# A change to a kernel

A Trainium2 kernel in raw Bass. Each change is traced through the code before it is run; then its result is given, and at the end why.

## The inputs

From the reference program:

~~~python
kernel_name = 'mk_prb_d1_jaxref_r8_002e7b'
_drawn_inputs = setup_inputs
def setup_inputs(seed: int=0):
    np.random.seed(seed)
    _w = jnp.asarray
    def _L0_attn_setup():
        import jax, jax.numpy as jnp
        import numpy as np
        D_MODEL = 512
        N_Q = 32
        N_KV = 8
        HD = 128
        SLIDE = 64
        def _gqa_swa_attention(q, k, v, slide):
            B, Hq, N, D = q.shape
            Hkv = k.shape[1]
            G = Hq // Hkv
            qg = q.reshape(B, Hkv, G, N, D)
            scale = 1.0 / jnp.sqrt(jnp.asarray(D, q.dtype))
            s = jnp.einsum('bhgnd,bhmd->bhgnm', qg, k) * scale
            i = jnp.arange(N)[:, None]
            j = jnp.arange(N)[None, :]
            mask = j <= i
            if slide > 0:
                mask = mask & (i - j < slide)
            s = jnp.where(mask[None, None, None], s, jnp.asarray(-jnp.inf, s.dtype))
            p = jax.nn.softmax(s, axis=-1)
            o = jnp.einsum('bhgnm,bhmd->bhgnd', p, v)
            return o.reshape(B, Hq, N, D)
        key = jax.random.key(seed)
        ks = jax.random.split(key, 5)
        std = 0.01
        x = jax.random.normal(ks[0], (2, 256, D_MODEL), dtype=jnp.float32)
        wq = jax.random.normal(ks[1], (N_Q * HD, D_MODEL), dtype=jnp.float32) * std
        wk = jax.random.normal(ks[2], (N_KV * HD, D_MODEL), dtype=jnp.float32) * std
        wv = jax.random.normal(ks[3], (N_KV * HD, D_MODEL), dtype=jnp.float32) * std
        wo = jax.random.normal(ks[4], (D_MODEL, N_Q * HD), dtype=jnp.float32) * std
        return {'x': x, 'wq': wq, 'wk': wk, 'wv': wv, 'wo': wo}
    _L0_attn_in = _L0_attn_setup()
    def _L0_ffn_setup():
        import jax, jax.numpy as jnp
        import numpy as np
        TOP_K = 2
        key = jax.random.key(seed)
        k0, k1, k2 = jax.random.split(key, 3)
        B, S, D, H, E = (4, 256, 512, 512, 8)
        sc = 1.0 / np.sqrt(D).astype(np.float32)
        x = jax.random.normal(k0, (B, S, D), dtype=jnp.float32)
        W_gate = jax.random.normal(k1, (D, E), dtype=jnp.float32) * sc
        b_gate = jnp.zeros((E,), dtype=jnp.float32)
        W_e = jax.random.normal(k2, (E, D, H), dtype=jnp.float32) * sc
        b_e = jnp.zeros((E, H), dtype=jnp.float32)
        return {'x': x, 'W_gate': W_gate, 'b_gate': b_gate, 'W_e': W_e, 'b_e': b_e}
    _L0_ffn_in = _L0_ffn_setup()
    _d = {'L0_attn_x': _L0_attn_in['x'], 'L0_attn_wq': _L0_attn_in['wq'], 'L0_attn_wk': _L0_attn_in['wk'], 'L0_attn_wv': _L0_attn_in['wv'], 'L0_attn_wo': _L0_attn_in['wo'], 'L0_ffn_W_gate': _L0_ffn_in['W_gate'], 'L0_ffn_b_gate': _L0_ffn_in['b_gate'], 'L0_ffn_W_e': _L0_ffn_in['W_e'], 'L0_ffn_b_e': _L0_ffn_in['b_e']}
    _x0 = _d['L0_attn_x']
    _d['L0_attn_x'] = jax.random.normal(jax.random.fold_in(jax.random.key(seed), 1), (2, 512, 512), dtype=_x0.dtype)
    del _x0
    return _d
def setup_inputs(seed=0):
    import zlib
    import numpy as np
    out = dict(_drawn_inputs(seed))
    spreads = {'L0_ffn_b_gate': (0.0, 0.1), 'L0_ffn_b_e': (0.0, 0.1)}
    factors = {'L0_attn_wq': 8.0, 'L0_attn_wk': 8.0, 'L0_attn_wv': 3.003, 'L0_attn_wo': 2.969}
    for name, (base, spread) in spreads.items():
        noise = np.random.default_rng([zlib.crc32(name.encode()), seed]).standard_normal(out[name].shape)
        drawn = base * np.exp(spread * noise) if base else spread * noise
        out[name] = jnp.asarray(drawn.astype(out[name].dtype))
    for name, factor in factors.items():
        out[name] = (out[name] * factor).astype(out[name].dtype)
    return out
~~~

## The kernel

This version passes the check below. Parts that the changes do not touch are left out, as marked.

~~~python
import concourse.bass as bass
from concourse import mybir
from contextlib import ExitStack
P = 128
NB, NTOK, DM = 2, 512, 512
ROWS = NB * NTOK
T = ROWS // P
TB = NTOK // P
KC = DM // P
HD = 128
HG = 4
G = 8
E = 8
W = 64
NJ = NTOK // W
KCOLS = W + NTOK
MT = 2 * ROWS // P + E - 1
MP = -(-MT // G)
ML = MT - (G - 1) * MP
NEG = -3.0e38
EPS = 1e-5
ITEM = [("k", 0), ("v", 0), ("t", 0), ("q", 0), ("q", 1), ("q", 2), ("q", 3)]
NI = len(ITEM)
HI_COUNT = [sum(k != "v" for k, _ in ITEM[:i + 1]) for i in range(NI)]
NH = HI_COUNT[-1]
STEPS = T + 2
ITEMS = {0: [(1, 2), (1, 3)], 1: [(1, 4), (1, 5)], 3: [(1, 6)],
         5: [(2, 0), (2, 1)], 6: [(2, 2), (2, 3)], 7: [(2, 4)], 8: [(2, 5), (2, 6)], 9: [(3, 0), (3, 1)]}
ITEM_AHEAD = (0, 1)
OUT_AHEAD = (0, 1)
X_EARLY = (1,)
Y_AHEAD = (2,)
X_STEP = {1: 0, 3: 1, 5: 2}
Y_STEP = {2: 0, 4: 1, 7: 2}
XG_BUF = [0, 1, 0]
CHUNKS = ["e0a", "e0b", "o0", "o1", "e1a", "e1b", "kv", "q0", "q1", "e2a", "e2b"]
SLOT = {"e0a": 0, "e0b": 1, "o0": 2, "o1": 3, "e1a": 0, "e1b": 1, "kv": 2, "q0": 3, "q1": 0, "e2a": 1, "e2b": 2}
FIRST = ["kv", "q0", "q1"]
NC, NF = len(CHUNKS), len(FIRST)
SUM_FIRST = [6, 7]
WARM = 40
FREE = 1
def chunks_of(last):
    return [c for c in CHUNKS if not (last and (c in FIRST or c in ("e2a", "e2b")))]
def tile_at(steps, step, last):
    c = steps.get(step)
    return None if c is None or (last and c >= ML) else c
def split_count(g, name, last=False):
    return NF + g * NC + chunks_of(last).index(name) + 1
def arrived(g, name, last=False):
    slot = SLOT[name]
    ahead = sum(SLOT[c] == slot for c in FIRST)
    a_pass = sum(SLOT[c] == slot for c in CHUNKS)
    order = chunks_of(last)
    return 16 * ahead + g * (16 * a_pass) + 16 * sum(SLOT[c] == slot for c in order[:order.index(name) + 1])
def build(nc, x, wq, wkv, wo, wg, bg, we, be, out):
    fp32, f32r, bf16 = mybir.dt.float32, mybir.dt.float32r, mybir.dt.bfloat16
    u32, i32 = mybir.dt.uint32, mybir.dt.int32
    ALU = mybir.AluOpType
    ACT = mybir.ActivationFunctionType
    AX = mybir.AxisListType
    SCALE = float(HD) ** -0.5
    xn_rows = nc.dram_tensor("xn_rows", (ROWS + P, DM), fp32, kind="Internal").ap()
    y_rows = nc.dram_tensor("y_rows", (ROWS + P, DM), fp32, kind="Internal").ap()
    NZ = 3
    ctx = ExitStack()
    with ctx:
        def sb(name, shape, dt=fp32):
            return ctx.enter_context(nc.sbuf_tensor(name, shape, dt))
        def pair(name, shape):
            return sb(name + "_hi", shape, f32r), sb(name + "_lo", shape, f32r)
        def sem(name):
            return ctx.enter_context(nc.semaphore(name))
        xT = pair("xT", [P, KC, ROWS])
        w_kv = pair("w_kv", [P, 2, KC, P])
        w_q = pair("w_q", [P, HG, KC, P])
        w_o = pair("w_o", [P, HG, DM])
        w_e = pair("w_e", [P, KC, DM])
        stage = sb("stage", [P, 4, 1024])
        kT_both = sb("kT", [P, 2, NB, KCOLS], f32r)
        kT = kT_both[:, 0, :, :], kT_both[:, 1, :, :]
        vT = sb("vT", [P, NTOK])
        v_both = sb("v", [P, NB, 2, TB, 2, HD], f32r)
        v = v_both[:, :, 0, :, :, :], v_both[:, :, 1, :, :, :]
        qT = pair("qT", [P, NB, NJ, HG, W])
        ring = sb("ring", [P, 4, DM])
        pr = ring[:, 0:2, :].rearrange("p b (c n) -> p b c n", c=4)
        xg = ring[:, 2:4, :]
        pT = pair("pT", [P, 2, HG, W])
        oT = pair("oT", [P, HG, P])
        xgT = pair("xgT", [P, KC, P])
        acc = sb("acc", [P, T, DM])
        y = sb("y", [P, DM])
        be_b = sb("be_b", [P, DM])
        ident = sb("ident", [P, P])
        mask = sb("mask", [P, 2, P])
        nmax = sb("nmax", [P, 2, 4])
        rsum = sb("rsum", [P, 2, 4])
        rinv = sb("rinv", [P, 4])
        carry = sb("carry", [P, 3 * MP + 1])
        stats = be_b[:, 192:240].rearrange("p (t n) -> p t n", n=6)
        mv = sb("mv", [P, T, 2])
        ve, sd, rs, tmp = (sb(n, [P, T]) for n in ("ve", "sd", "rs", "tmp"))
        wg_f = be_b[:, 320:352].rearrange("p (k e) -> p k e", e=E)
        bg_b = sb("bg_b", [P, E])
        fold = sb("fold", [P, E])
        below = sb("below", [P, P], bf16)
        ones = sb("ones", [P, P], bf16)
        member = sb("member", [P, T, E], bf16)
        iota_e = sb("iota_e", [P, E])
        iota_t = sb("iota_t", [P, MT])
        steps = sb("steps", [P, 8])
        before = be_b[:, 256:320].rearrange("p (e f) -> p e f", f=E)
        lg = be_b[:, 0:64].rearrange("p (t e) -> p t e", e=E)
        top = be_b[:, 64:128].rearrange("p (t n) -> p t n", n=8)
        topi = be_b[:, 128:192].bitcast(u32).rearrange("p (t n) -> p t n", n=8)
        topf = sb("topf", [P, T, 2])
        tiles_e, tile0, tile1 = (sb(n, [P, E]) for n in ("tiles_e", "tile0", "tile1"))
        expert_f = sb("expert_f", [P, MT])
        expert = sb("expert", [P, MT], i32)
        rank, rtile, rfull, pos, in_tile, off = (sb(n, [P, 2 * T]) for n in
                                                 ("rank", "rtile", "rfull", "pos", "in_tile", "off"))
        base_t = sb("base_t", [P, 2 * T])
        lane = sb("lane", [P, 1])
        lane_rows = sb("lane_rows", [P, 1])
        slot_token = sb("slot_token", [P, MT], u32)
        idx = [sb(f"idx{c}", [P, 1], u32) for c in range(MP)]
        scratch = ring[:, :, :].rearrange("p b n -> p (b n)")
        is_top = scratch[:, 0:128].rearrange("p (a e) -> p a e", e=E)
        prod = scratch[:, 128:256].rearrange("p (a e) -> p a e", e=E)
        cmp_q = scratch[:, 256:368].rearrange("p (a j) -> p a j", j=7)
        cmp_n = scratch[:, 384:448].rearrange("p (e j) -> p e j", j=8)
        prod_e = scratch[:, 448:512].rearrange("p (e f) -> p e f", f=E)
        cmp_t = scratch[:, 512:512 + MT * E].rearrange("p (i e) -> p i e", e=E)
        prod2 = scratch[:, 704:832].rearrange("p (a e) -> p a e", e=E)
        is_tile = scratch[:, 1024:1024 + 2 * T * MT].rearrange("p (a i) -> p a i", i=MT)
        row_parts = scratch[:, 1408:1408 + 2 * T * MT].bitcast(bf16).rearrange("p (a h i) -> p a h i", h=2, i=MT)
        iota_p = be_b[:, 352:352 + P]
        is_lane = stage[:, 1, :].bitcast(bf16).rearrange("p (a n) -> p a n", n=P)
        lgT = stage[:, 1, :]
        y_in = stage[:, :, :].rearrange("p s (t n) -> p (s t) n", n=DM)
        def bank(name):
            return ctx.enter_context(nc.psum_tensor(name, [P, 512], fp32))
        p_item = [bank("p_item0"), bank("p_item1")]
        p_scores = ctx.enter_context(nc.psum_tensor("p_scores", [P, 4, 2, P], fp32))
        p_main, p_small = p_scores[:, :, 0, :], p_scores[:, :, 1, :]
        p_logit = [p_scores[:, 2 * h:2 * h + 2, :, :].rearrange("p a b n -> p (a b n)") for h in range(2)]
        p_pt, p_o, p_out, p_y = bank("p_pt"), bank("p_o"), bank("p_out"), bank("p_y")
        p_ln = [p_pt, p_o, p_y, p_out]
        x_in = [sem(f"x_in{i}") for i in range(T)]
        small_in = sem("small_in")
        w_in = [sem(f"w_in{i}") for i in range(4)]
        w_hi, w_split = sem("w_hi"), sem("w_split")
        be_in = sem("be_in")
        consts, wg_done, pool_chain, dve_chain = sem("consts"), sem("wg_done"), sem("pool_chain"), sem("dve_chain")
        ident_made = sem("ident_made")
        cleared = sem("cleared")
        ln_var, ln_sd, ln_xn = sem("ln_var"), sem("ln_sd"), sem("ln_xn")
        ln_t, ln_hi, ln_lo = sem("ln_t"), sem("ln_hi"), sem("ln_lo")
        xn_kept = [sem(f"xn_kept{i}") for i in range(4)]
        pad_kept = sem("pad_kept")
        lgT_mm, lgT_out, lg_mm, lg_read = sem("lgT_mm"), sem("lgT_out"), sem("lg_mm"), sem("lg_read")
        member_done, rank_mm, routed = sem("member_done"), sem("rank_mm"), sem("routed")
        tiles_done, lanes_done, table_mm, table_done = sem("tiles_done"), sem("lanes_done"), sem("table_mm"), sem("table_done")
        v_shifted = sem("v_shifted")
        item_mm, item_hi, item_out = sem("item_mm"), sem("item_hi"), sem("item_out")
        s_mm, s_masked, s_read, s_max = sem("s_mm"), sem("s_masked"), sem("s_read"), sem("s_max")
        p_exp, p_inv, p_norm = sem("p_exp"), sem("p_inv"), sem("p_norm")
        pt_mm, pt_hi, pt_lo = sem("pt_mm"), sem("pt_hi"), sem("pt_lo")
        o_mm, o_hi, o_lo = sem("o_mm"), sem("o_hi"), sem("o_lo")
        out_mm, out_acc = sem("out_mm"), sem("out_acc")
        idx_done = sem("idx_done")
        xg_in = [sem("xg_in0"), sem("xg_in1")]
        x_mm, x_hi, x_lo = sem("x_mm"), sem("x_hi"), sem("x_lo")
        y_mm, y_bias, y_relu = sem("y_mm"), sem("y_bias"), sem("y_relu")
        y_added = sem("y_added")
        summed, stored = sem("summed"), sem("stored")
        def F(a):
            return a.bitcast(fp32)
        def nth(g, half, i):
            return g * (2 * NI) + half * NI + i
        def items_in(step, last):
            return [(half, i) for half, i in ITEMS.get(step, []) if half == 1 or not last]
        def unit(g, u):
            return FREE + g * T + u
        def tile(g, c):
            return FREE + g * MP + c
        block = ctx.enter_context(nc.Block())
        @block.sync
        def _(sp):
            att = {"kv": lambda g: wkv[g, :, :], "q0": lambda g: wq[g, :, 0:1024], "q1": lambda g: wq[g, :, 1024:2048],
                   "o0": lambda g: wo[g, :, 0:1024], "o1": lambda g: wo[g, :, 1024:2048]}
            for t in range(T):
                sp.dma_start(acc[:, t, :], x[t * P:(t + 1) * P, :]).then_inc(x_in[t], 16)
                if t == TB - 1:
                    sp.dma_start(stage[:, SLOT["kv"], :], att["kv"](0)).then_inc(w_in[SLOT["kv"]], 16)
            sp.dma_start(wg_f[:, :, :], wg.rearrange("(k p) e -> p k e", p=P)).then_inc(small_in, 16)
            sp.dma_start(bg_b[:, :], bg.partition_broadcast(P)).then_inc(small_in, 16)
            for c in FIRST[1:]:
                sp.dma_start(stage[:, SLOT[c], :], att[c](0)).then_inc(w_in[SLOT[c]], 16)
            sp.wait_ge(cleared, 1)
            sp.dma_start(xn_rows[ROWS:ROWS + P, :], y[:, :]).then_inc(pad_kept, 16)
            for t in range(T):
                sp.wait_ge(ln_xn, t + 1)
                sp.dma_start(xn_rows[t * P:(t + 1) * P, :], ring[:, t % 4, :]).then_inc(xn_kept[t % 4], 16)
            def shift_v(g, half):
                b = half % 2
                sp.wait_ge(item_out, nth(g, half, 2) + 1)
                blocks = F(v_both)[:, b, :, :, :, :].rearrange("p h c o d -> p (h c) o d")
                sp.dma_start(blocks[W:P, :, 0, :], blocks[0:W, :, 1, :]).then_inc(v_shifted, 16)
                for h in range(2):
                    c = h * TB
                    sp.dma_start(blocks[0:W, c + 1:c + TB, 0, :], blocks[W:P, c:c + TB - 1, 1, :]).then_inc(v_shifted, 16)
            sp.wait_ge(consts, 1)
            shift_v(0, 0)
            sp.wait_ge(routed, 1)
            sp.wait_ge(table_mm, 1)
            def a_pass(g, last):
                order = chunks_of(last)
                for n, name in enumerate(order):
                    s = SLOT[name]
                    prev = [c for c in order[:n] if SLOT[c] == s]
                    sp.wait_ge(w_split, split_count(g, prev[-1], last) if prev else NF + g * NC)
                    if name[0] == "e":
                        c, half = int(name[1]), "ab".index(name[2])
                        if half == 0:
                            e = sp.value_load(expert[0:1, bass.ds(g * MP + c, 1)], min_val=0, max_val=E - 1)
                        src = we[bass.ds(e, 1), :, half * 1024:(half + 1) * 1024].rearrange("o p n -> (o p) n")
                        sp.dma_start(stage[:, s, :], src).then_inc(w_in[s], 16)
                        if half == 1:
                            sp.wait_ge(y_bias, tile(g, c))
                            sp.dma_start(be_b[:, :], be[bass.ds(e, 1), :].rearrange("o n -> (o n)").partition_broadcast(P)
                                         ).then_inc(be_in, 16)
                    else:
                        sp.dma_start(stage[:, s, :], att[name](g + 1 if name in FIRST else g)).then_inc(w_in[s], 16)
                    if name == "e1a":
                        shift_v(g, 1)
                if not last:
                    shift_v(g, 2)
            with sp.Fori(0, G - 1) as g:
                a_pass(g, False)
            a_pass(G - 1, True)
            sp.wait_ge(y_added, 16 * (NZ + MT))
            sp.wait_ge(w_split, split_count(G - 1, "e1b", True))
            for t in range(T):
                sp.dma_start(y_in[:, t, :], y_rows[t * P:(t + 1) * P, :]).then_inc(x_in[t], 16)
            for t in range(T):
                sp.wait_ge(summed, T if t in SUM_FIRST else len(SUM_FIRST) + t + 1)
                sp.wait_ge(out_acc, unit(G - 1, t + 1))
                sp.dma_start(out[t * P:(t + 1) * P, :], acc[:, t, :]).then_inc(stored, 16)
            sp.wait_ge(stored, 16 * T)
        @block.gpsimd
        def _(pool):
            pool.sem_inc(idx_done, FREE)
            chain = [0]
            def link(ins):
                chain[0] += 1
                ins.then_inc(pool_chain, 1)
                pool.wait_ge(pool_chain, chain[0])
            def select(a, op, fill, base, pattern, mult):
                link(nc.gpsimd.affine_select(out=a, in_=a, compare_op=op, fill=fill, base=base,
                                             pattern=pattern, channel_multiplier=mult))
            def iota(a, pattern, base, mult):
                nc.gpsimd.iota(a, pattern=pattern, base=base, channel_multiplier=mult,
                               allow_small_or_imprecise_dtypes=True)
            link(nc.gpsimd.memset(ident[:, :], 0.0))
            nc.gpsimd.affine_select(out=ident[:, :], in_=ident[:, :], compare_op=ALU.not_equal, fill=1.0, base=0,
                                    pattern=[[-1, P]], channel_multiplier=1).then_inc(ident_made, 1)
            nc.gpsimd.memset(y[:, :], 0.0)
            iota(lane[:, :], [[0, 1]], 0, 1)
            iota(lane_rows[:, :], [[0, 1]], ROWS, 1)
            iota(base_t[:, :], [[P, T], [0, 2]], -ROWS, 0)
            iota(iota_p, [[1, P]], 0, 0)
            link(nc.gpsimd.memset(fold[:, :], 0.0))
            select(fold[:, :], ALU.not_equal, 1.0, 0, [[-1, E]], 1)
            select(fold[:, :], ALU.not_equal, 1.0, -E, [[-1, E]], 1)
            nc.gpsimd.memset(F(xgT[0])[:, :, :], 0.0).then_inc(cleared, 1)
            for b in range(NB):
                nc.gpsimd.memset(F(kT[0])[:, b, 0:W], 0.0)
                nc.gpsimd.memset(F(kT[1])[:, b, 0:W], 0.0)
                nc.gpsimd.memset(F(v_both)[0:W, b, :, 0, 0, :], 0.0)
            iota(iota_e[:, :], [[1, E]], 0, 0)
            iota(iota_t[:, :], [[1, MT]], 0, 0)
            iota(steps[:, :], [[P, 8]], 0, 0)
            link(nc.gpsimd.memset(ones[:, :], 1.0))
            link(nc.gpsimd.memset(below[:, :], 1.0))
            select(below[:, :], ALU.is_gt, 0.0, 0, [[1, P]], -1)
            link(nc.gpsimd.memset(before[:, :, :], 1.0))
            select(before[:, :, :], ALU.is_gt, 0.0, 0, [[1, E], [-1, E]], 0)
            nc.gpsimd.tensor_tensor(carry[:, 0:1], iota_e[:, 0:1], iota_e[:, 0:1], ALU.add).then_inc(consts, 1)
            carried = [0]
            halves = {"kv": [h[:, :, :, :].rearrange("p a k m -> p (a k m)") for h in w_kv]}
            for n in range(2):
                halves[f"q{n}"] = [h[:, 2 * n:2 * n + 2, :, :].rearrange("p a k m -> p (a k m)") for h in w_q]
                halves[f"o{n}"] = [h[:, 2 * n:2 * n + 2, :].rearrange("p k m -> p (k m)") for h in w_o]
                for c in range(MP):
                    halves[f"e{c}{'ab'[n]}"] = [h[:, 2 * n:2 * n + 2, :].rearrange("p k m -> p (k m)") for h in w_e]
            def lo(name, count):
                pool.wait_ge(w_hi, count)
                hi_ap, lo_ap = halves[name]
                nc.gpsimd.tensor_tensor(lo_ap, stage[:, SLOT[name], :], F(hi_ap), ALU.subtract).then_inc(w_split, 1)
            def held():
                carried[0] = carried[0] % (3 * MP) + 1
                n = carried[0]
                nc.gpsimd.tensor_tensor(carry[:, n:n + 1], iota_e[:, 0:1], iota_e[:, 0:1], ALU.add)
# ... lines 306 to 332 left out
            def gather(g, c):
                pool.wait_ge(y_added, 16 * (NZ - MP + 1) + g * (16 * MP) + 16 * c)
                pool.wait_ge(x_mm, tile(g, 0) if c < 2 else tile(g, 1))
                held()
                nc.gpsimd.tensor_copy(idx[c][:, :], slot_token[:, bass.ds(g * MP + c, 1)]).then_inc(idx_done, 1)
                pool.wait_ge(idx_done, tile(g, c) + 1)
                held()
                nc.gpsimd.indirect_dma_start(xg[:, XG_BUF[c], :], None, xn_rows,
                                             bass.IndirectOffsetOnAxis(ap=idx[c][:, 0:1], axis=0)
                                             ).then_inc(xg_in[XG_BUF[c]], 16)
            def add(g, c):
                pool.wait_ge(y_relu, tile(g, c) + 1)
                pool.wait_ge(y_added, 16 * NZ + g * (16 * MP) + 16 * c)
                held()
                nc.gpsimd.indirect_dma_start(y_rows, bass.IndirectOffsetOnAxis(ap=idx[c][:, 0:1], axis=0),
                                             y[:, :], None, compute_op=ALU.add).then_inc(y_added, 16)
            def a_pass(g, last):
                gather(g, 0)
                gather(g, 1)
                for name in ("e0a", "e0b", "o0", "o1"):
                    lo(name, split_count(g, name, last))
                add(g, 0)
                for name in ("e1a", "e1b"):
                    lo(name, split_count(g, name, last))
                if not last:
                    gather(g, 2)
                if not last:
                    for name in FIRST:
                        lo(name, split_count(g, name))
                add(g, 1)
                if not last:
                    for name in ("e2a", "e2b"):
                        lo(name, split_count(g, name, last))
                    add(g, 2)
            with pool.Fori(0, G - 1) as g:
                a_pass(g, False)
            a_pass(G - 1, True)
            for t in SUM_FIRST + [t for t in range(T) if t not in SUM_FIRST]:
                pool.wait_ge(x_in[t], 32)
                pool.wait_ge(out_acc, unit(G - 2, t + 1) if t in SUM_FIRST else unit(G - 1, t + 1))
                nc.gpsimd.tensor_tensor(acc[:, t, :], acc[:, t, :], y_in[:, t, :], ALU.add).then_inc(summed, 1)
        @block.scalar
        def _(act):
            for signal in (p_exp, pt_hi, o_hi, x_hi, y_relu):
                act.sem_inc(signal, FREE)
            hi_of = {"kv": w_kv[0][:, :, :, :].rearrange("p a k m -> p (a k m)")}
            for n in range(2):
                hi_of[f"q{n}"] = w_q[0][:, 2 * n:2 * n + 2, :, :].rearrange("p a k m -> p (a k m)")
                hi_of[f"o{n}"] = w_o[0][:, 2 * n:2 * n + 2, :].rearrange("p k m -> p (k m)")
                for c in range(MP):
                    hi_of[f"e{c}{'ab'[n]}"] = w_e[0][:, 2 * n:2 * n + 2, :].rearrange("p k m -> p (k m)")
            def hi(name, count):
                act.wait_ge(w_in[SLOT[name]], count)
                nc.scalar.copy(hi_of[name], stage[:, SLOT[name], :]).then_inc(w_hi, 1)
            def item(g, half, i):
                kind, n = ITEM[i]
                if kind == "v":
                    return
                b = half % 2
                act.wait_ge(item_mm, nth(g, half, i) + 1)
                src = p_item[(half * NI + i) % 2]
                if kind == "k":
                    nc.scalar.copy(kT[0][:, b, W:KCOLS], src[:, :]).then_inc(item_hi, 1)
                elif kind == "q":
                    nc.scalar.copy(qT[0][:, b, :, n, :],
                                   src[:, :].rearrange("p (j q) -> p j q", j=NJ)).then_inc(item_hi, 1)
                else:
                    nc.scalar.copy(v[0][:, b, :, 1, :],
                                   src[:, :].rearrange("p (j d) -> p j d", j=4)).then_inc(item_hi, 1)
            def root(half):
                act.wait_ge(ln_var, half + 1)
                at = slice(half * TB, (half + 1) * TB)
                nc.scalar.activation(sd[:, at], ve[:, at], ACT.Sqrt).then_inc(ln_sd, 1)
            def x_hi_half(t):
                act.wait_ge(ln_t, t + 1)
                nc.scalar.copy(xT[0][:, :, t * P:(t + 1) * P],
                               p_ln[t % 4][:, :].rearrange("p (k c) -> p k c", k=KC)).then_inc(ln_hi, 1)
            root(0)
            hi("kv", 16)
            for t in range(TB):
                x_hi_half(t)
            hi("q0", 16)
            hi("q1", 16)
            root(1)
            item(0, 0, 0)
            x_hi_half(4)
            x_hi_half(5)
            item(0, 0, 2)
            item(0, 0, 3)
            x_hi_half(6)
            x_hi_half(7)
            def logits_out(h):
                act.wait_ge(lgT_mm, h + 1)
                nc.scalar.copy(lgT[:, h * 512:(h + 1) * 512], p_logit[h]).then_inc(lgT_out, 1)
            logits_out(0)
            logits_out(1)
            for i in range(4, NI):
                item(0, 0, i)
            item(0, 1, 0)
            item(0, 1, 1)
            def rows_hi(g, s, last):
                if tile_at(X_STEP, s, last) is not None:
                    act.wait_ge(x_mm, tile(g, X_STEP[s]) + 1)
                    nc.scalar.copy(xgT[0][:, :, :].rearrange("p k c -> p (k c)"), p_y[:, :]).then_inc(x_hi, 1)
            def a_pass(g, last):
                for s in range(STEPS):
                    mine = items_in(s, last)
                    ahead = int(s in OUT_AHEAD)
                    for half, i in mine[:ahead]:
                        item(g, half, i)
                    if 1 <= s <= T:
                        act.wait_ge(pt_mm, unit(g, s))
                        nc.scalar.copy(pT[0][:, :, :, :].rearrange("p j h q -> p (j h q)"),
                                       p_pt[:, :]).then_inc(pt_hi, 1)
                    if s in X_EARLY:
                        rows_hi(g, s, last)
                    if s == 0:
                        act.wait_ge(y_mm, tile(g, 0))
                        for name in ("e0a", "e0b"):
                            hi(name, arrived(g, name, last))
                    if s == 1:
                        act.wait_ge(out_mm, unit(g, 0))
                        for name in ("o0", "o1"):
                            hi(name, arrived(g, name, last))
                    if s < T:
                        act.wait_ge(s_max, unit(g, s + 1))
                        for c in range(4):
                            e = nc.scalar.activation(pr[:, s % 2, c, :], pr[:, s % 2, c, :], ACT.Exp,
                                                     bias=nmax[:, s % 2, c:c + 1], scale=1.0,
                                                     accum_out=rsum[:, s % 2, c:c + 1])
                        e.then_inc(p_exp, 1)
                    for half, i in mine[ahead:]:
                        item(g, half, i)
                    if s == 4 and not last:
                        for name in FIRST[1:]:
                            hi(name, arrived(g, name))
                    if s not in X_EARLY:
                        rows_hi(g, s, last)
                    if tile_at(Y_STEP, s, last) is not None:
                        c = Y_STEP[s]
                        act.wait_ge(y_bias, tile(g, c) + 1)
                        act.wait_ge(y_added, 16 * NZ + g * (16 * MP) + 16 * c)
                        nc.scalar.activation(y[:, :], p_y[:, :], ACT.Relu, scale=0.5).then_inc(y_relu, 1)
                    if 1 <= s <= T:
                        act.wait_ge(o_mm, unit(g, s))
                        nc.scalar.copy(oT[0][:, :, :].rearrange("p h (j q) -> p j h q", j=2),
                                       p_o[:, :].rearrange("p (j h q) -> p j h q", j=2, h=HG)).then_inc(o_hi, 1)
                    if s in (2, 4) and tile_at(Y_STEP, {2: 4, 4: 7}[s], last) is not None:
                        act.wait_ge(y_mm, tile(g, s // 2))
                        for name in (f"e{s // 2}a", f"e{s // 2}b"):
                            hi(name, arrived(g, name, last))
                    if s == 3 and not last:
                        act.wait_ge(item_mm, nth(g, 2, 0))
                        hi("kv", arrived(g, "kv"))
            with act.Fori(0, G - 1) as g:
                a_pass(g, False)
            a_pass(G - 1, True)
        @block.vector
        def _(dve):
            for signal in (s_masked, s_read, s_max, p_inv, p_norm, pt_lo, o_lo, out_acc, x_lo, y_bias):
                dve.sem_inc(signal, FREE)
            chain = [0]
            def link(ins):
                chain[0] += 1
                ins.then_inc(dve_chain, 1)
                dve.wait_ge(dve_chain, chain[0])
            def item(g, half, i):
                kind, n = ITEM[i]
                b = half % 2
                src = p_item[(half * NI + i) % 2]
                if kind == "v":
                    dve.wait_ge(item_mm, nth(g, half, i) + 1)
                    nc.vector.tensor_copy(vT[:, :], src[:, :]).then_inc(item_out, 1)
                    return
                dve.wait_ge(item_hi, g * (2 * NH) + half * NH + HI_COUNT[i])
                if kind == "k":
                    nc.vector.tensor_tensor(kT[1][:, b, W:KCOLS], src[:, :], F(kT[0])[:, b, W:KCOLS],
                                            ALU.subtract).then_inc(item_out, 1)
                elif kind == "q":
                    nc.vector.tensor_tensor(qT[1][:, b, :, n, :], src[:, :].rearrange("p (j q) -> p j q", j=NJ),
                                            F(qT[0])[:, b, :, n, :], ALU.subtract).then_inc(item_out, 1)
                else:
                    nc.vector.tensor_tensor(v[1][:, b, :, 1, :], src[:, :].rearrange("p (j d) -> p j d", j=4),
                                            F(v[0])[:, b, :, 1, :], ALU.subtract).then_inc(item_out, 1)
            def statistics(half):
                at = slice(half * TB, (half + 1) * TB)
                for t in range(half * TB, (half + 1) * TB):
                    dve.wait_ge(x_in[t], 16)
                    nc.vector.bn_stats(stats[:, t, :], acc[:, t, :]).then_inc(dve_chain, 1)
                    chain[0] += 1
                dve.wait_ge(dve_chain, chain[0])
                for t in range(half * TB, (half + 1) * TB):
                    ins = nc.vector.bn_aggr(mv[:, t, :], stats[:, t, :])
                link(ins)
                nc.vector.tensor_scalar(ve[:, at], mv[:, at, 1], EPS, None, ALU.add).then_inc(ln_var, 1)
                dve.wait_ge(ln_var, half + 1)
                dve.wait_ge(ln_sd, half + 1)
                link(nc.vector.reciprocal(rs[:, at], sd[:, at]))
                link(nc.vector.tensor_tensor(tmp[:, at], rs[:, at], rs[:, at], ALU.mult))
                link(nc.vector.tensor_tensor(tmp[:, at], tmp[:, at], ve[:, at], ALU.mult))
                link(nc.vector.tensor_scalar(tmp[:, at], tmp[:, at], -0.5, 1.5, ALU.mult, ALU.add))
                link(nc.vector.tensor_tensor(rs[:, at], rs[:, at], tmp[:, at], ALU.mult))
            def xn(t):
                if t >= 4:
                    dve.wait_ge(ln_t, t - 3)
                    dve.wait_ge(xn_kept[t % 4], 16)
                nc.vector.tensor_scalar(ring[:, t % 4, :], acc[:, t, :], mv[:, t, 0:1], rs[:, t:t + 1],
                                        ALU.subtract, ALU.mult).then_inc(ln_xn, 1)
            def xlo(t):
                dve.wait_ge(ln_hi, t + 1)
                at = slice(t * P, (t + 1) * P)
                nc.vector.tensor_tensor(xT[1][:, :, at], p_ln[t % 4][:, :].rearrange("p (k c) -> p k c", k=KC),
                                        F(xT[0])[:, :, at], ALU.subtract).then_inc(ln_lo, 1)
# ... lines 546 to 580 left out
            def over(a, n, m):
                return a.unsqueeze(2).to_broadcast([P, n, m])
            def row(a, n, m):
                return a.unsqueeze(1).to_broadcast([P, n, m])
# ... lines 585 to 611 left out
            item(0, 0, 6)
            nc.vector.tensor_tensor(is_lane, row(iota_p, n_tk, P), over(pos[:, :], n_tk, P), ALU.is_equal).then_inc(lanes_done, 1)
            item(0, 1, 0)
            item(0, 1, 1)
            dve.wait_ge(table_mm, 1)
            part = p_out[:, P:P + 2 * MT]
            link(nc.vector.tensor_scalar(expert_f[:, :], part[:, 0:MT], lane_rows[:, 0:1], None, ALU.add))
            nc.vector.tensor_tensor(slot_token[:, :], part[:, MT:2 * MT], expert_f[:, :], ALU.add).then_inc(table_done, 1)
            def add_out(g, u, last):
                dve.wait_ge(out_mm, unit(g, u + 1))
                if last and u in SUM_FIRST:
                    dve.wait_ge(summed, SUM_FIRST.index(u) + 1)
                nc.vector.tensor_tensor(acc[:, u, :], p_out[:, :], acc[:, u, :], ALU.add).then_inc(out_acc, 1)
            def rows_lo(g, s, last):
                if tile_at(X_STEP, s, last) is not None:
                    dve.wait_ge(x_hi, tile(g, X_STEP[s]) + 1)
                    nc.vector.tensor_tensor(xgT[1][:, :, :].rearrange("p k c -> p (k c)"), p_y[:, :],
                                            F(xgT[0])[:, :, :].rearrange("p k c -> p (k c)"),
                                            ALU.subtract).then_inc(x_lo, 1)
            def a_pass(g, last):
                for s in range(STEPS):
                    mine = items_in(s, last)
                    ahead = int(s in ITEM_AHEAD)
                    for half, i in mine[:ahead]:
                        item(g, half, i)
                    if s < T:
                        dve.wait_ge(s_mm, unit(g, s + 1))
                        dve.wait_ge(pt_mm, unit(g, max(s - 1, 0)))
                        scores = pr[:, s % 2, :, :]
                        if s % TB == 0:
                            for jj in range(2):
                                at = slice(2 * jj, 2 * jj + 2)
                                ins = nc.vector.scalar_tensor_tensor(
                                    scores[:, at, :], p_small[:, at, :], SCALE,
                                    mask[:, jj:jj + 1, :].to_broadcast([P, 2, P]), ALU.mult, ALU.add)
                            ins.then_inc(s_masked, 1)
                        else:
                            nc.vector.scalar_tensor_tensor(scores, p_small, SCALE, mask[:, 1:2, :].to_broadcast([P, 4, P]),
                                                           ALU.mult, ALU.add).then_inc(s_masked, 1)
                        dve.wait_ge(s_masked, unit(g, s + 1))
                        nc.vector.scalar_tensor_tensor(scores, p_main, SCALE, scores, ALU.mult, ALU.add
                                                       ).then_inc(s_read, 1)
                        dve.wait_ge(s_read, unit(g, s + 1))
                        nc.vector.tensor_reduce(nmax[:, s % 2, :], scores, AX.X, ALU.max, negate=True).then_inc(s_max, 1)
                    if 1 <= s <= T:
                        dve.wait_ge(pt_hi, unit(g, s))
                        nc.vector.tensor_tensor(pT[1][:, :, :, :].rearrange("p j h q -> p (j h q)"), p_pt[:, :],
                                                F(pT[0])[:, :, :, :].rearrange("p j h q -> p (j h q)"),
                                                ALU.subtract).then_inc(pt_lo, 1)
                    if s in X_EARLY:
                        rows_lo(g, s, last)
                    for half, i in mine[ahead:1]:
                        item(g, half, i)
                    sum_first = s > TB and not mine
                    if sum_first:
                        add_out(g, s - 2, last)
                    if s < T:
                        dve.wait_ge(p_exp, unit(g, s + 1))
                        nc.vector.reciprocal(rinv[:, :], rsum[:, s % 2, :]).then_inc(p_inv, 1)
                        dve.wait_ge(p_inv, unit(g, s + 1))
                        nc.vector.tensor_tensor(pr[:, s % 2, :, :], pr[:, s % 2, :, :], over(rinv[:, :], 4, P),
                                                ALU.mult).then_inc(p_norm, 1)
                    for half, i in mine[1:]:
                        item(g, half, i)
                    if s not in X_EARLY:
                        rows_lo(g, s, last)
                    if tile_at(Y_STEP, s, last) is not None:
                        c = Y_STEP[s]
                        dve.wait_ge(y_mm, tile(g, c) + 1)
                        dve.wait_ge(be_in, g * (16 * MP) + 16 * (c + 1))
                        nc.vector.tensor_tensor(p_y[:, :], p_y[:, :], be_b[:, :], ALU.add).then_inc(y_bias, 1)
                    if s >= 2 and not sum_first:
                        add_out(g, s - 2, last)
                    if 1 <= s <= T:
                        dve.wait_ge(o_hi, unit(g, s))
                        nc.vector.tensor_tensor(oT[1][:, :, :].rearrange("p h (j q) -> p j h q", j=2),
                                                p_o[:, :].rearrange("p (j h q) -> p j h q", j=2, h=HG),
                                                F(oT[0])[:, :, :].rearrange("p h (j q) -> p j h q", j=2),
                                                ALU.subtract).then_inc(o_lo, 1)
            with dve.Fori(0, G - 1) as g:
# ... lines 692 to 694 left out
        def _(pe):
            for signal in (s_mm, pt_mm, o_mm, out_mm, x_mm, y_mm):
                pe.sem_inc(signal, FREE)
            def product(out_ap, terms):
                n = 0
                for (ah, al), (bh, bl) in terms:
                    for a, b in ((ah, bh), (ah, bl), (al, bh)):
                        n += 1
                        ins = nc.tensor.matmul(out_ap, a, b, start=(n == 1), stop=(n == 3 * len(terms)))
                return ins
            def cut(halves, *index):
                return halves[0][index], halves[1][index]
            A = slice(None)
            def item(g, half, i, last=False):
# ... lines 709 to 711 left out
                if i == 0 and half in (0, 2):
                    pe.wait_ge(w_split, 1 if half == 0 else split_count(g, "kv"))
                if i == 3 and half in (0, 2):
                    pe.wait_ge(w_split, 2 if half == 0 else split_count(g, "q0"))
                if i == 5 and half in (0, 2):
                    pe.wait_ge(w_split, NF if half == 0 else split_count(g, "q1"))
                if half != 0 or i >= 2:
                    pe.wait_ge(item_out, nth(g, half, i if kind == "t" else i - 1))
# ... lines 720 to 727 left out
            def x_transposed(t):
                pe.wait_ge(ln_xn, t + 1)
                if t >= 4:
                    pe.wait_ge(ln_lo, t - 3)
                for k in range(KC):
                    ins = nc.tensor.transpose(p_ln[t % 4][:, k * P:(k + 1) * P], ring[:, t % 4, k * P:(k + 1) * P],
                                              ident[:, :])
                ins.then_inc(ln_t, 1)
# ... lines 736 to 751 left out
            def logits(h):
                pe.wait_ge(ln_lo, (h + 1) * TB)
                for k in range(KC):
                    for n, a in enumerate(xT):
                        ins = nc.tensor.matmul(p_logit[h], xgT[0][:, k, :], a[:, k, h * 512:(h + 1) * 512],
                                               start=(k + n == 0), stop=(k + n == KC))
                ins.then_inc(lgT_mm, 1)
# ... lines 759 to 761 left out
            for t in range(T):
                pe.wait_ge(lgT_out, t // TB + 1)
                ins = nc.tensor.matmul(p_y[:, t * E:(t + 1) * E], lgT[:, t * P:(t + 1) * P], fold[:, :],
                                       start=True, stop=True)
            ins.then_inc(lg_mm, 1)
# ... lines 767 to 784 left out
            for a in range(2 * T):
                ins = nc.tensor.matmul(p_out[:, P:P + 2 * MT], is_lane[:, a, :],
                                       row_parts[:, a, :, :].rearrange("p h i -> p (h i)"),
                                       start=(a == 0), stop=(a == 2 * T - 1), skip_group_check=True)
            ins.then_inc(table_mm, 1)
            def expert(g, s, last):
                if tile_at(Y_STEP, s, last) is not None:
                    c = Y_STEP[s]
                    pe.wait_ge(w_split, split_count(g, f"e{c}b", last))
                    pe.wait_ge(x_lo, tile(g, c) + 1)
                    product(p_y[:, :], [(cut(xgT, A, k, A), cut(w_e, A, k, A)) for k in range(KC)]).then_inc(y_mm, 1)
            def a_pass(g, last):
                for s in range(STEPS):
# ... lines 798 to 801 left out
                    if s < T:
                        b, t = divmod(s, TB)
                        pe.wait_ge(item_out, nth(g, 1 + b, 0))
                        pe.wait_ge(s_read, unit(g, s))
                        if s == 0:
                            pe.wait_ge(consts, 1)
# ... lines 808 to 818 left out
                    if 1 <= s <= T:
                        u = s - 1
                        pe.wait_ge(p_norm, unit(g, u + 1))
                        pe.wait_ge(pt_lo, unit(g, u))
                        for c in range(4):
                            ins = nc.tensor.transpose(p_pt[:, c * P:(c + 1) * P], pr[:, u % 2, c, :], ident[:, :])
# ... lines 825 to 842 left out
                    if s >= 2:
                        u = s - 2
                        if u == 0:
                            pe.wait_ge(w_split, split_count(g, "o1", last))
                        pe.wait_ge(out_acc, unit(g, u))
                        pe.wait_ge(o_hi, unit(g, u + 1))
                        for h in range(HG):
                            for n in range(2):
                                nc.tensor.matmul(p_out[:, :], oT[0][:, h, :], w_o[n][:, h, :],
                                                 start=(h + n == 0), stop=False)
                        pe.wait_ge(o_lo, unit(g, u + 1))
                        for h in range(HG):
                            ins = nc.tensor.matmul(p_out[:, :], oT[1][:, h, :], w_o[0][:, h, :],
                                                   start=False, stop=(h == HG - 1))
                        ins.then_inc(out_mm, 1)
                    if 1 <= s <= T:
                        u = s - 1
                        b, t = divmod(u, TB)
                        pe.wait_ge(pt_lo, unit(g, u + 1))
                        pe.wait_ge(o_lo, unit(g, u))
                        if t == 0:
                            pe.wait_ge(v_shifted, 48 * (2 * g + b + 1))
                        for jj in range(2):
                            ins = product(p_o[:, jj * 256:(jj + 1) * 256],
                                          [(cut(v, A, b, t, jj, A), cut(pT, A, jj, A, A))])
                        ins.then_inc(o_mm, 1)
            with pe.Fori(0, G - 1) as g:
                a_pass(g, False)
            a_pass(G - 1, True)
def kernel(**inputs):
# ... lines 873 to 875 left out
    def arr(name):
        return np.asarray(inputs[name])
    def heads(w, n):
        return np.ascontiguousarray(w.reshape(G, n, HD, KC, P).transpose(0, 4, 1, 3, 2).reshape(G, P, n * KC * HD))
    a = {
        "x": np.ascontiguousarray(arr("L0_attn_x").reshape(ROWS, DM)),
        "wq": heads(arr("L0_attn_wq"), HG),
        "wkv": np.concatenate([heads(arr("L0_attn_wk"), 1), heads(arr("L0_attn_wv"), 1)], axis=2),
        "wo": np.ascontiguousarray(arr("L0_attn_wo").reshape(DM, G, HG, HD).transpose(1, 3, 2, 0)
                                   .reshape(G, HD, HG * DM)),
        "wg": np.ascontiguousarray(arr("L0_ffn_W_gate")),
        "bg": np.ascontiguousarray(arr("L0_ffn_b_gate")),
# ... lines 888 to 892 left out
    args = [nc.dram_tensor(f"in_{n}", v.shape, mybir.dt.from_np(v.dtype), kind="ExternalInput").ap()
            for n, v in a.items()]
    args.append(nc.dram_tensor("out_0", (ROWS, DM), mybir.dt.float32, kind="ExternalOutput").ap())
# ... lines 896 to 899 left out
~~~

## The check

Each version is built for the chip and then run in the instruction-level simulator with its race detector on. The run must end, and the outputs must be finite and agree with the reference within bounds. A version can fail by a data race, a semaphore race, a deadlock, NaN or inf, wrong values, a read of memory that it has not written, or a refusal by the build. The simulator fills memory that was never written with NaN and refuses most reads of bytes that still belong to an earlier tile.

## Change 1, to the kernel above

~~~diff
--- before.py
+++ after.py
@@ -136,8 +136,8 @@
         is_tile = scratch[:, 1024:1024 + 2 * T * MT].rearrange("p (a i) -> p a i", i=MT)
         row_parts = scratch[:, 1408:1408 + 2 * T * MT].bitcast(bf16).rearrange("p (a h i) -> p a h i", h=2, i=MT)
         iota_p = be_b[:, 352:352 + P]
-        is_lane = stage[:, 1, :].bitcast(bf16).rearrange("p (a n) -> p a n", n=P)
-        lgT = stage[:, 1, :]
+        is_lane = stage[:, SLOT["o1"], :].bitcast(bf16).rearrange("p (a n) -> p a n", n=P)
+        lgT = stage[:, SLOT["o1"], :]
         y_in = stage[:, :, :].rearrange("p s (t n) -> p (s t) n", n=DM)
         def bank(name):
             return ctx.enter_context(nc.psum_tensor(name, [P, 512], fp32))
@@ -214,13 +214,14 @@
             sp.wait_ge(consts, 1)
             shift_v(0, 0)
             sp.wait_ge(routed, 1)
-            sp.wait_ge(table_mm, 1)
             def a_pass(g, last):
                 order = chunks_of(last)
                 for n, name in enumerate(order):
                     s = SLOT[name]
                     prev = [c for c in order[:n] if SLOT[c] == s]
                     sp.wait_ge(w_split, split_count(g, prev[-1], last) if prev else NF + g * NC)
+                    if name == "o1":
+                        sp.wait_ge(table_mm, 1)
                     if name[0] == "e":
                         c, half = int(name[1]), "ab".index(name[2])
                         if half == 0:
@@ -424,6 +425,7 @@
             def logits_out(h):
                 act.wait_ge(lgT_mm, h + 1)
                 nc.scalar.copy(lgT[:, h * 512:(h + 1) * 512], p_logit[h]).then_inc(lgT_out, 1)
+            act.wait_ge(w_split, 2)
             logits_out(0)
             logits_out(1)
             for i in range(4, NI):
@@ -468,15 +470,15 @@
                             hi(name, arrived(g, name))
                     if s not in X_EARLY:
                         rows_hi(g, s, last)
+                    if 1 <= s <= T:
+                        act.wait_ge(o_mm, unit(g, s))
+                        nc.scalar.copy(oT[0][:, :, :].rearrange("p h (j q) -> p j h q", j=2),
+                                       p_o[:, :].rearrange("p (j h q) -> p j h q", j=2, h=HG)).then_inc(o_hi, 1)
                     if tile_at(Y_STEP, s, last) is not None:
                         c = Y_STEP[s]
                         act.wait_ge(y_bias, tile(g, c) + 1)
                         act.wait_ge(y_added, 16 * NZ + g * (16 * MP) + 16 * c)
                         nc.scalar.activation(y[:, :], p_y[:, :], ACT.Relu, scale=0.5).then_inc(y_relu, 1)
-                    if 1 <= s <= T:
-                        act.wait_ge(o_mm, unit(g, s))
-                        nc.scalar.copy(oT[0][:, :, :].rearrange("p h (j q) -> p j h q", j=2),
-                                       p_o[:, :].rearrange("p (j h q) -> p j h q", j=2, h=HG)).then_inc(o_hi, 1)
                     if s in (2, 4) and tile_at(Y_STEP, {2: 4, 4: 7}[s], last) is not None:
                         act.wait_ge(y_mm, tile(g, s // 2))
                         for name in (f"e{s // 2}a", f"e{s // 2}b"):
~~~

### Trace

1. The hunks in order.
 - Hunk 1: `is_lane` and `lgT` move from `stage[:, 1, :]` to `stage[:, SLOT["o1"], :]`, which is slot 3. Shape and dtype are unchanged.
 - Hunk 2: on sync, `sp.wait_ge(table_mm, 1)` leaves the point before `a_pass` and comes back inside it, only under `if name == "o1"`.
 - Hunk 3: on scalar, `act.wait_ge(w_split, 2)` is added before `logits_out(0)`.
 - Hunk 4: on scalar, the `o_mm` wait with the copy `p_o` to `oT[0]` now precedes the Relu from `p_y` to `y`.

2. Slot 3, first user. `FIRST` stages kv in slot 2, q0 in slot 3 and q1 in slot 0. q0 is read from slot 3 by `hi("q0", 16)` on scalar and by the gpsimd subtraction in `lo`, which increments `w_split`. Can `lgT` overwrite q0 before gpsimd has read it? The tensor queue reads `pe.wait_ge(w_split, 2 if half == 0 ...)` for q0, so count 2 stands for kv and q0. Scalar now waits for 2 before writing `lgT`, and its own read is covered too, by the `w_hi` that gpsimd waited on before the subtraction. Closed.

3. Can that new wait hang? Scalar already ran `item(0, 0, 3)`, which waits on `item_mm` of item 3, and the tensor queue issues that item only after `w_split` is 2. The count is therefore met by the time scalar arrives. Closed by that line.

4. Slot 3, next user. o1 of pass 0 has no earlier chunk in `order`, so it waits for `w_split` 3, and then for `table_mm` 1. The table matmuls are the readers of `is_lane`, and the increment sits on the last of them. `lgT` was read by earlier matmuls on the same queue. Closed. In later trips `table_mm` stays at 1, so the wait passes.

5. What the old wait covered besides slot 1. Pass 0 issues e0a, e0b, o0, o1. e0a goes to slot 0 after `w_split` 3, so q1 is finished there. e0b goes to slot 1, which no longer holds `lgT` or `is_lane`. o0 goes to slot 2, whose kv is split. The stage writes before o1 are safe.

6. e0b also carries a second DMA: half is 1, so `sp.wait_ge(y_bias, tile(g, c))` runs with `tile(0, 0) = FREE + 0 = 1`. Vector does `dve.sem_inc(signal, FREE)` for `y_bias` at its start, so this is met at once. Then `sp.dma_start(be_b[:, :], be[...])` writes all 512 columns of `be_b`. Who still uses those bytes? `iota_p = be_b[:, 352:352 + P]` is columns 352 to 479, and `lg`, `top`, `topi`, `stats`, `before` and `wg_f` lie in the others.

7. The reader is on vector: `nc.vector.tensor_tensor(is_lane, row(iota_p, n_tk, P), ...)`, with `.then_inc(lanes_done, 1)`. Does anything on sync order the `be_b` DMA after it? Formerly `table_mm` did, because the matmuls counted by it read `is_lane`. Now, before the DMA, sync has `cleared` 1, `ln_xn` up to 8, `consts`, the `item_out` wait of `shift_v(0, 0)` (item 2), `routed` 1, `w_split` 3 and `y_bias` 1. `ln_xn` 8 and `item_out` 3 are met long before: the read follows the `xn` rows and `item(0, 0, 6)`. `w_split` 3 comes from gpsimd's splits of kv, q0 and q1, which do not wait for vector's read, and `y_bias` 1 is the initial increment.

8. That leaves `routed`. Its increment is in lines left out. The printed read increments only `lanes_done`, and the printed vector code from `item(0, 0, 6)` onward never increments `routed`. `routed` guards sync's `value_load` of `expert`, so it naturally belongs to the computation before the read. Then sync may pass it while vector is still at `item(0, 0, 6)` or inside the 2048-element `is_lane` compare. A DMA write and an engine read meet on `be_b[:, 352:480]` with no semaphore between them. Only a `routed` raised elsewhere after `lanes_done` would close it, and no printed line shows that.

9. Hunk 4. Can scalar's earlier `o_mm` wait form a cycle? At step 2, the tensor queue's o products wait for `pt_lo` and `o_lo`, and its output product waits for the `w_split` count of o1, `out_acc`, `o_hi` and `o_lo`; none printed needs this step's `y_relu`. Vector's `y_bias` precedes its `o_lo`, and waits for `y_mm` and `be_in`, not for Relu. Gpsimd's `add` merely comes later. `p_y` is refilled by the next gathered rows, at step 3 or later, whose waits are left out; by then scalar has done Relu of step 2 regardless. At steps 4 and 7 the same order holds. No hang is visible.

10. Weighing. The slot move is properly guarded, and the reorder looks harmless. The removed wait also protected the aliases in `be_b`, and the moved wait comes two chunks after the bias DMA. The forecast is a race on `iota_p` between sync's `be_b` load and vector's `is_lane` compare. The remaining doubt is the unseen increment of `routed`.

Verdict before the run: it fails with a data race (chance of passing: 10 in 100).

### Result

The version failed with a data race.

~~~text
RaceCondition: Single-core race (core 0)
WRITE(be_b) without proper synchronization with prior op READ(be_b) which is DVE instruction #90, but this WRITE is only synchronized with DVE instructions through #85. The current op is SDMA packets on HWDGE queue of SP (qSPDynamicHW) engines 0,1,2,3,4,5,6,7,8,9,10,11,12,13,14,15 (#27 on engine 0).
Prior Instruction I-1197 : DVE TensorTensor out=[dt.bfloat16@stage_set+6144:[[8192, 128], [1, 2048]]] in=[dt.float32@be_b_set+352:[[512, 128], [0, 16], [1, 128]], dt.float32@pos_set:[[16, 128], [1, 16], [0, 128]]] op=AluOpType.is_equal  update:S[lanes_done]++1
Current Instruction I-132 :  SP DMACopy out=[dt.float32@be_b_set:[[512, 128], [1, 512]], R64[SP_bcreg0_lo:SP_bcreg0_hi]] in=[dt.float32@in_be_set:R[SP_tmp_130][[0, 128], [1, 512]], R64[SP_bcreg0_lo:SP_bcreg0_hi]] queue=qSPDynamicHW mode=Copy oob_is_err=True cce_op=AluOpType.bypass single_packet=False ant_dge_precooked=True  update:S[be_in]+=16
~~~

## Trying a fix

Steps 7 and 8 found this fault: I-1197, DVE #90, reads `iota_p` at `be_b_set+352`, while the bias DMA I-132 is ordered only through DVE #85. A `table_mm` wait before that DMA restores the order and leaves the stage loads of e0a and e0b early.

~~~diff
--- before.py
+++ after.py
@@ -230,4 +230,5 @@
                         sp.dma_start(stage[:, s, :], src).then_inc(w_in[s], 16)
                         if half == 1:
+                            sp.wait_ge(table_mm, 1)
                             sp.wait_ge(y_bias, tile(g, c))
                             sp.dma_start(be_b[:, :], be[bass.ds(e, 1), :].rearrange("o n -> (o n)").partition_broadcast(P)
~~~

The table matmuls read `is_lane`, so `table_mm` at 1 stands behind DVE #90 and the earlier uses of `be_b` that the old wait covered. No table work needs a later sync load, so a deadlock is unlikely, and later trips pass at once. The `o1` wait stays. What remains is a fault hidden by the first one, from the earlier e0a and e0b loads or from the scalar reorder; both look ordered in the printed lines. Chance of passing: 90 in 100.

The patched version passed the check.

The patched version passed the check with the slot move and the Relu reorder in place; it was not run on a chip. The wait cures the fault. It gives up an overlap: sync runs in order, so o0's load now also waits for `table_mm`, and the wait at `o1` adds no order. That the table matmuls wait for `lanes_done` rests on left-out lines; the pass supports it. The reorder was not tested alone. The try's remark that it looks ordered in the printed lines goes too far: the waits of the tensor queue before the next writes to `p_y` are left out, and `o_hi` no longer stands behind the Relu.

## Why change 1 failed

The rule is the message's: the write must be synchronized with the prior read. In the passing kernel `sp.wait_ge(table_mm, 1)` before `a_pass` protected these lines. A chip is exposed too: the Trainium skill's overview calls unsynced concurrent access to one memory a real hazard, and its SBUF page says that DMA and engine ports are separate. If the load landed first, bias values would stand in for the lane numbers; not run.

The trace in hindsight. The forecast before the run was right. Steps 6 to 8 decided it. Step 9's claim that scalar "has done Relu of step 2 regardless" by the time `p_y` is refilled rests on left-out waits; no printed line proves it. The patched version keeps the Relu reorder and passes, which agrees with step 9's "No hang is visible".

Step 8 rested on left-out lines for `routed`; the message settles that doubt, since the read lies beyond the Vector instructions that sync was ordered after. Step 7's "Formerly table_mm did" assumes a `lanes_done` wait on the tensor queue that is not printed; the pass of the patched version supports it. Step 3 likewise assumes unprinted `item_mm` increments. The slot count holds: the message's offset 6144 is 3 × 2048 bf16 elements, slot 3. The patched version keeps that slot move.

To carry over. When a wait is moved later, list every operation between its old place and its new one. Check the bytes of each, aliased views included, for an earlier conflicting access that no remaining wait covers; here it was the read of `iota_p` inside `be_b`.
